# A change to a kernel

A Trainium2 kernel in Tile for eight cores. Each change is traced through the code before it is run; then its result is given, and at the end why.

## The inputs

From the reference program:

~~~python
kernel_name = 'mk_recurrent_d1_jaxref_r4_863e00'
~~~

The reference program's inputs, by name, type and shape, before any split over the cores:

~~~text
L0_attn_src: bfloat16 [4, 2048, 256]
L0_attn_Wq: bfloat16 [256, 1024]
L0_attn_bq: bfloat16 [1024]
L0_attn_Wk: bfloat16 [256, 1024]
L0_attn_bk: bfloat16 [1024]
L0_attn_Wv: bfloat16 [256, 1024]
L0_attn_bv: bfloat16 [1024]
L0_attn_Wo: bfloat16 [1024, 256]
L0_attn_bo: bfloat16 [256]
L0_attn_W1: bfloat16 [256, 1024]
L0_attn_b1: bfloat16 [1024]
L0_attn_W2: bfloat16 [1024, 256]
L0_attn_b2: bfloat16 [256]
L0_attn_g1: bfloat16 [256]
L0_attn_be1: bfloat16 [256]
L0_attn_g2: bfloat16 [256]
L0_attn_be2: bfloat16 [256]
L0_ffn_w_gate: bfloat16 [704, 256]
L0_ffn_w_up: bfloat16 [704, 256]
L0_ffn_w_down: bfloat16 [256, 704]
~~~

## The kernel

This version passes the check below.

~~~python
from contextlib import ExitStack
from concourse import bass, mybir
from concourse.masks import make_identity
F32 = mybir.dt.float32
BF16 = mybir.dt.bfloat16
F16 = mybir.dt.float16
ALU = mybir.AluOpType
ACTF = mybir.ActivationFunctionType
AX = mybir.AxisListType
NT = 8
D = 256
HD = 1024
FF = 1024
INNER = 704
NB = 44
GROUPS = [list(range(8))]
I16 = mybir.dt.int16
def input_shard_spec():
    return {
        "L0_attn_src": (("core_a", "core_b"), "hbm", None),
        "L0_ffn_w_gate": (("core_a", "core_b", "hbm"), None),
        "L0_ffn_w_up": (("core_a", "core_b", "hbm"), None),
        "L0_ffn_w_down": (("core_a", "core_b", "hbm"), None),
    }
def kernel(tc, ins, outs):
    nc = tc.nc
    V, A, P, T, S = nc.vector, nc.scalar, nc.gpsimd, nc.tensor, nc.sync
    src = ins["L0_attn_src"]
    out = outs[0]
    pid = V.partition_id()
    def row(name):
        return ins[name][:].rearrange("(o n) -> o n", o=1)
    with (
        tc.manual_schedule(),
        tc.sbuf_pool(name="const", bufs=1) as cp,
        tc.sbuf_pool(name="work", bufs=2) as wp,
        tc.psum_pool(name="pbig", bufs=2) as pb,
        ExitStack() as es,
    ):
        p1_cm = tc.sbuf_pool(name="p1", bufs=1)
        p1 = p1_cm.__enter__()
        x_sb = cp.tile([128, NT, D], BF16, name="x_sb")
        xv = src.rearrange("a (p t) d -> (a p) t d", p=128)
        S.dma_start(out=x_sb[:, 0:4, :], in_=xv[:, 0:4, :])
        bq1 = p1.tile([32, 2, 32], BF16, name="bq1")
        A.dma_start(out=bq1[:, 0, :], in_=ins["L0_attn_bk"][:].rearrange("(p n) -> p n", p=32))
        A.dma_start(out=bq1[:, 1, :], in_=ins["L0_attn_bq"][:].rearrange("(p n) -> p n", p=32))
        wk = p1.tile([128, 2, HD], BF16, name="wk")
        A.dma_start(out=wk[:], in_=ins["L0_attn_Wk"].rearrange("(k p) n -> p k n", p=128))
        rk = p1.tile([128, HD], BF16, name="rk", tag="rr", bufs=2)
        A.dma_start(out=rk[:], in_=ins["L0_attn_Wk"][255:256, :].to_broadcast([128, HD]))
        S.dma_start(out=x_sb[:, 4:8, :], in_=xv[:, 4:8, :])
        wgu = p1.tile([88, 2, D], BF16, name="wgu")
        S.dma_start(out=wgu[:, 0, :], in_=ins["L0_ffn_w_gate"][:, :])
        S.dma_start(out=wgu[:, 1, :], in_=ins["L0_ffn_w_up"][:, :])
        wd = p1.tile([32, INNER], BF16, name="wd")
        S.dma_start(out=wd[:], in_=ins["L0_ffn_w_down"][:, :])
        wq = p1.tile([128, 2, HD], BF16, name="wq")
        S.dma_start(out=wq[:], in_=ins["L0_attn_Wq"].rearrange("(k p) n -> p k n", p=128))
        rq = p1.tile([128, HD], BF16, name="rq", tag="rr", bufs=2)
        S.dma_start(out=rq[:], in_=ins["L0_attn_Wq"][255:256, :].to_broadcast([128, HD]))
        ident = cp.tile([128, 128], BF16, name="ident")
        make_identity(nc, ident[:])
        mhalf = cp.tile([128, 8], F32, name="mhalf")
        P.memset(mhalf[:], -0.5)
        mone = cp.tile([128, 1], F32, name="mone")
        P.memset(mone[:], -1.0)
        xb = p1.tile([128, NT, D], BF16, name="xb")
        P.memset(xb[:, :, 255:256], 1.0)
        pg_cm = tc.psum_pool(name="pg", bufs=1)
        pg = pg_cm.__enter__()
        zt = cp.tile([128, 512], BF16, name="zt")
        V.memset(zt[:], 0.0)
        def keep_warm(ps, n):
            for _ in range(n):
                T.matmul(ps, zt[:, 0:128], zt[:], start=True, stop=True)
        st6 = cp.tile([128, NT, 6], F32, name="st6")
        mv = cp.tile([128, NT, 2], F32, name="mv")
        rstd = cp.tile([128, NT], F32, name="rstd")
        nmr = cp.tile([128, NT], F32, name="nmr")
        ve = cp.tile([128, NT], F32, name="ve")
        x16 = cp.tile([128, NT, D], F16, name="x16")
        xT = p1.tile([128, 2, 1024], BF16, name="xT")
        def ln0_stats(t0, n):
            bs = slice(t0, t0 + n)
            for t in range(t0, t0 + n):
                V.bn_stats(out=st6[:, t, :], in_=x_sb[:, t, :])
            for t in range(t0, t0 + n):
                V.bn_aggr(out=mv[:, t, :], in_=st6[:, t, :])
            V.tensor_scalar(ve[:, bs], mv[:, bs, 1], 1e-5, None, ALU.add)
            P.tensor_tensor(rstd[:, bs], ve[:, bs], mhalf[:, 0:n], ALU.pow)
        def ln0_xb(t):
            V.tensor_scalar(xb[:, t, 0:255], x_sb[:, t, 0:255], mv[:, t, 0:1], rstd[:, t : t + 1], ALU.subtract, ALU.mult)
        def ln0_xT(t):
            tp = pg.tile([128, 2, 2, 128], BF16, name="tp", tag="pt", bufs=2)
            for i in range(2):
                for k in range(2):
                    T.transpose(tp[:, k, i, :], xb[:, t + i, k * 128 : (k + 1) * 128], ident[:])
            A.copy(xT[:, :, t * 128 : t * 128 + 256], tp[:].rearrange("p k t n -> p k (t n)"))
        def fold(eng, w, r, brow):
            eng.tensor_tensor(w[:, 0, :], w[:, 0, :], r[:], ALU.subtract)
            eng.tensor_tensor(w[0:127, 1, :], w[0:127, 1, :], r[0:127, :], ALU.subtract)
            S.dma_start(out=w[127:128, 1, :], in_=brow)
        kvbd = p1.tile([128, 8, 128], BF16, name="kvbd")
        ksbd = p1.tile([128, 8, 16], BF16, name="ksbd")
        hs1 = p1.tile([128, 16], BF16, name="hs1")
        hsel = p1.tile([128, 8, 128], BF16, name="hsel")
        tmask = p1.tile([128, NT], BF16, name="tmask")
        ones_r = cp.tile([1, 128], BF16, name="ones_r")
        g2h = cp.tile([128, D], BF16, name="g2h")
        be2h = cp.tile([128, D], BF16, name="be2h")
        hqs = [cp.tile([128, 768], BF16, name=f"hq{i}") for i in range(2)]
        onehot = p1.tile([128, 2], BF16, name="onehot")
        ident16 = cp.tile([128, 128], F16, name="ident16")
        def pool_consts():
            P.tensor_copy(ident16[:], ident[:])
            P.memset(onehot[:], 0.0)
            P.affine_select(out=onehot[:], in_=onehot[:], compare_op=ALU.not_equal, fill=1.0, base=-127, pattern=[[0, 2]], channel_multiplier=1)
            V.memset(kvbd[:], 0.0)
            V.memset(ksbd[:], 0.0)
            P.memset(hs1[:], 0.0)
            for q in range(8):
                P.affine_select(out=hs1[:], in_=hs1[:], compare_op=ALU.not_equal, fill=1.0, base=-16 * q, pattern=[[-1, 16]], channel_multiplier=1)
            P.tensor_copy(hsel[:].rearrange("p c (i d) -> p (c i) d", i=2), hs1[:].unsqueeze(2).to_broadcast([128, 16, 64]))
        def pool_consts2():
            P.memset(tmask[:], 1.0)
            P.affine_select(out=tmask[:], in_=tmask[:], compare_op=ALU.is_ge, fill=0.0, base=0, pattern=[[-16, NT]], channel_multiplier=1)
            P.affine_select(out=tmask[:], in_=tmask[:], compare_op=ALU.is_ge, fill=0.0, base=15, pattern=[[16, NT]], channel_multiplier=-1)
            P.memset(ones_r[:], 1.0)
            for h in hqs:
                P.memset(h[:, 704:768], 0.0)
        pool_consts()
        ln0_stats(0, 2)
        V.tensor_scalar(bq1[:], bq1[:], 1.0, None, ALU.add)
        warm = pg.tile([128, 512], F32, name="warm", tag="pt", bufs=2)
        keep_warm(warm[:], 11)
        ln0_stats(2, 2)
        ln0_xb(0)
        ln0_xb(1)
        ln0_xT(0)
        pool_consts2()
        fold(V, wk, rk, bq1[:, 0, :])
        ln0_xb(2)
        ln0_xb(3)
        ln0_xT(2)
        ln0_stats(4, 4)
        wv = p1.tile([128, 2, HD], BF16, name="wv")
        S.dma_start(out=wv[:], in_=ins["L0_attn_Wv"].rearrange("(k p) n -> p k n", p=128))
        rv = p1.tile([128, HD], BF16, name="rv", tag="rr", bufs=2)
        S.dma_start(out=rv[:], in_=ins["L0_attn_Wv"][255:256, :].to_broadcast([128, HD]))
        wo = p1.tile([128, 8, D], BF16, name="wo")
        S.dma_start(out=wo[:], in_=ins["L0_attn_Wo"].rearrange("(c p) n -> p c n", p=128))
        w1 = cp.tile([128, 2, FF], BF16, name="w1")
        S.dma_start(out=w1[:], in_=ins["L0_attn_W1"].rearrange("(k p) n -> p k n", p=128))
        w2 = cp.tile([128, 8, D], BF16, name="w2")
        S.dma_start(out=w2[:], in_=ins["L0_attn_W2"].rearrange("(c p) n -> p c n", p=128))
        def row_bcast(name):
            t = cp.tile([128, D], BF16, name="rb_" + name)
            S.dma_start(out=t[:], in_=row(name).to_broadcast([128, D]))
            return t
        g2_r = row_bcast("L0_attn_g2")
        be2_r = row_bcast("L0_attn_be2")
        bo_1 = cp.tile([1, D], BF16, name="bo_1")
        S.dma_start(out=bo_1[:], in_=row("L0_attn_bo"))
        b2_1 = cp.tile([1, D], BF16, name="b2_1")
        S.dma_start(out=b2_1[:], in_=row("L0_attn_b2"))
        cols = cp.tile([128, 12], BF16, name="cols")
        colf = cp.tile([128, 12], F32, name="colf")
        with nc.allow_non_contiguous_dma(reason="small vectors"):
            S.dma_start(out=cols[:, 0:2], in_=ins["L0_attn_g1"][:].rearrange("(k p) -> p k", p=128))
            S.dma_start(out=cols[:, 2:4], in_=ins["L0_attn_be1"][:].rearrange("(k p) -> p k", p=128))
            S.dma_start(out=cols[:, 4:12], in_=ins["L0_attn_b1"][:].rearrange("(k p) -> p k", p=128))
        GT = p1.tile([128, 2, HD], BF16, name="GT")
        g_ps = [None, None]
        qT = cp.tile([128, 8, 1024], BF16, name="qT")
        def elu1(dst, ps):
            e = wp.tile([128, 1024], BF16, name="e", tag="e")
            A.activation(e[:], ps, ACTF.Exp, bias=mone[:])
            V.scalar_tensor_tensor(dst, e[:], 1.0, ps, ALU.min, ALU.max)
        def k_mm(u):
            h, p = divmod(u, 4)
            kp = pb.tile([128, 2, 512], F32, name="kp", tag="big")
            for i in range(2):
                t = 2 * p + i
                for k in range(2):
                    T.matmul(kp[:, i, :], xT[:, k, t * 128 : (t + 1) * 128], wk[:, k, h * 512 : (h + 1) * 512], start=(k == 0), stop=(k == 1))
            return kp
        def k_elu(kp):
            kb = wp.tile([128, 2, 512], BF16, name="kb", tag="kb")
            elu1(kb[:].rearrange("p i n -> p (i n)"), kp[:].rearrange("p i n -> p (i n)"))
            return kb
        def k_g(u, kb):
            h, p = divmod(u, 4)
            if p == 0:
                g_ps[h] = pg.tile([128, 2, 512], F32, name="g", tag="g")
            for i in range(2):
                for m in range(2):
                    T.matmul(g_ps[h][:, m, :], xb[:, 2 * p + i, m * 128 : (m + 1) * 128], kb[:, i, :], start=(p == 0 and i == 0), stop=(p == 3 and i == 1))
        def g_out(h):
            if h == 0:
                A.copy(GT[:, :, 0:512], g_ps[0][:])
            else:
                A.copy(GT[:, 0, 512:1024], g_ps[1][:, 0, :])
                V.tensor_copy(GT[:, 1, 512:1024], g_ps[1][:, 1, :])
        def scale_of(am, sc, rs, src3):
            return [
                lambda: V.tensor_reduce(am, src3, AX.X, ALU.max, apply_absolute_value=True),
                lambda: V.tensor_scalar(sc, am, 1.0 / 6.0, 1e-12, ALU.mult, ALU.max),
                lambda: V.reciprocal(rs, sc),
            ]
        def round_c(sq, vf):
            A.copy(sq, vf)
        def round_c2(sq):
            return [
                lambda: V.tensor_scalar(sq.bitcast(I16), sq.bitcast(I16), 0x7F80, None, ALU.bitwise_and),
                lambda: V.tensor_scalar(sq, sq, 1.0, 96.0, ALU.max, ALU.mult),
            ]
        def run(*ls):
            ls = [list(l) for l in ls]
            while any(ls):
                for l in ls:
                    if l:
                        l.pop(0)()
        wguq = p1.tile([88, 2, 16, 16], F16, name="wguq")
        wdq = p1.tile([32, 16, NB], BF16, name="wdq")
        class WQ:
            def __init__(self, tag, parts, n, src3, perm):
                nblk = n // 16
                self.parts, self.n, self.nblk, self.src3, self.perm = parts, n, nblk, src3, perm
                self.am = p1.tile([parts, nblk], F32, name="wam" + tag)
                self.sc = p1.tile([parts, nblk], F32, name="wsc" + tag)
                self.rs = p1.tile([parts, nblk], F32, name="wrs" + tag)
                self.v = wp.tile([parts, n], F32, name="wv" + tag, tag="hv")
                self.sq = wp.tile([parts, n], BF16, name="wsq" + tag, tag="hsq")
                self.tb = wp.tile([parts, n], BF16, name="wtb" + tag, tag="htb")
            def s1(self):
                return scale_of(self.am[:], self.sc[:], self.rs[:], self.src3) + [
                    lambda: V.tensor_scalar(self.rs[:], self.rs[:], 1.0 - 2.0 ** -14, None, ALU.mult),
                    lambda: P.tensor_tensor(self.perm(self.v), self.src3, self.rs[:].unsqueeze(2).to_broadcast([self.parts, self.nblk, 16]), ALU.mult),
                ]
            def s2(self):
                return round_c2(self.sq[:]) + [lambda: P.tensor_tensor(self.tb[:], self.v[:], self.sq[:], ALU.add)]
            def s3(self):
                V.tensor_tensor(self.tb[:], self.tb[:], self.sq[:], ALU.subtract)
        qgu = WQ("gu", 88, 512, wgu[:].rearrange("p a (b j) -> p (a b) j", j=16), lambda v: v[:].rearrange("p (a j b) -> p a b j", a=2, j=16))
        qd = WQ("d", 32, INNER, wd[:].rearrange("p (b j) -> p b j", j=16), lambda v: v[:].rearrange("p (j b) -> p b j", j=16))
        wguT = p1.tile([128, 4, 88], F16, name="wguT")
        wdT = p1.tile([128, 6, 32], BF16, name="wdT")
        wguG = p1.tile([128, 8, 4, 88], F16, name="wguG")
        wdG = p1.tile([128, 8, 6, 32], BF16, name="wdG")
        kvx = p1.tile([128, 528], BF16, name="kvx")
        def w_s4():
            qgu.s3()
            qd.s3()
            for a in range(2):
                P.tensor_tensor(
                    wguq[:, a], qgu.tb[:].rearrange("p (a j b) -> p a j b", a=2, j=16)[:, a],
                    qgu.sc[:, a * 16 : a * 16 + 16].unsqueeze(1).to_broadcast([88, 16, 16]), ALU.mult)
            P.tensor_tensor(wdq[:], qd.tb[:].rearrange("p (j b) -> p j b", j=16), qd.sc[:].unsqueeze(1).to_broadcast([32, 16, NB]), ALU.mult)
            P.memset(wdT[:, 5, :], 0.0)
        def w_s5():
            tpw = pg.tile([128, 4, 128], F16, name="tpw", tag="pt", bufs=2)
            wguq_f = wguq[:].rearrange("p a j b -> p a (j b)")
            for a in range(2):
                for k in range(2):
                    T.transpose(tpw[:, a * 2 + k, 0:88], wguq_f[:, a, k * 128 : (k + 1) * 128], ident16[0:88, 0:88])
            A.copy(wguT[:], tpw[:, :, 0:88])
            tpd = pg.tile([128, 6, 32], BF16, name="tpd", tag="pt", bufs=2)
            wdq_f = wdq[:].rearrange("p j b -> p (j b)")
            for c in range(6):
                w = min(128, INNER - c * 128)
                T.transpose(tpd[:w, c, :], wdq_f[:, c * 128 : c * 128 + w], ident[0:32, 0:32])
            A.copy(wdT[:, 0:5, :], tpd[:, 0:5, :])
            A.copy(wdT[0:64, 5, :], tpd[0:64, 5, :])
            with tc.collective(replica_groups=GROUPS, shared_outs=[wguG[:], wdG[:]], sems=2) as cc:
                r0, r1 = cc.sems
                i0 = cc.remote_dma_broadcast_einops(
                    wguG[:].rearrange("p r a n -> p r (a n)"), wguT[:].rearrange("p a n -> p (a n)"),
                    remote_sem=r0, repeat="R p f -> S p R f")
                i1 = cc.remote_dma_broadcast_einops(
                    wdG[:].rearrange("p r c n -> p r (c n)"), wdT[:].rearrange("p c n -> p (c n)"),
                    remote_sem=r1, repeat="R p f -> S p R f")
                cc.wait_inc(r0, i0, acquire=[wguG[:]])
                cc.wait_inc(r1, i1, acquire=[wdG[:]])
        xqT = p1.tile([128, 2, 1024], F16, name="xqT")
        class XQ:
            def __init__(self, t0):
                self.t0 = t0
            def s1(self):
                t0 = self.t0
                self.xf = xf = wp.tile([128, 2, D], F32, name="xf", tag="xf")
                self.am = wp.tile([128, 32], F32, name="xam", tag="xam")
                self.sc = wp.tile([128, 32], F32, name="xsc", tag="xsc")
                self.rs = rs = wp.tile([128, 32], F32, name="xrs", tag="xrs")
                self.sch = wp.tile([128, 32], F16, name="xsch", tag="xsch", bufs=3)
                self.v = v = wp.tile([128, 2, 16, 16], F32, name="xv", tag="xv")
                for t in range(t0, t0 + 2):
                    A.activation(xf[:, t - t0, :], x_sb[:, t, :], ACTF.Identity, bias=nmr[:, t : t + 1], scale=rstd[:, t : t + 1])
                xs = xf[:].rearrange("p t (b j) -> p (t b) j", j=16)
                def mul(t):
                    P.tensor_tensor(
                        v[:, t].rearrange("p j b -> p b j"), xs[:, t * 16 : t * 16 + 16, :],
                        rs[:, t * 16 : t * 16 + 16].unsqueeze(2).to_broadcast([128, 16, 16]), ALU.mult)
                return scale_of(self.am[:], self.sc[:], rs[:], xs) + [
                    lambda: V.tensor_copy(self.sch[:], self.sc[:]), lambda: mul(0), lambda: mul(1),
                    lambda: P.tensor_copy(x16[:, t0 : t0 + 2, :], xf[:]),
                ]
            def s2(self):
                self.sq = wp.tile([128, 512], BF16, name="xsq", tag="xsq")
                self.tb = wp.tile([128, 512], BF16, name="xtb", tag="xtb")
                vf = self.v[:].rearrange("p t j b -> p (t j b)")
                round_c(self.sq[:], vf)
                return round_c2(self.sq[:]) + [lambda: P.tensor_tensor(self.tb[:], vf, self.sq[:], ALU.add)]
            def s3(self):
                tb = self.tb
                xq = wp.tile([128, 2, 256], F16, name="xq", tag="xq")
                def mul(t):
                    V.tensor_tensor(
                        xq[:, t, :].rearrange("p (j b) -> p j b", j=16), tb[:].rearrange("p (t j b) -> p t j b", t=2, j=16)[:, t],
                        self.sch[:, t * 16 : t * 16 + 16].unsqueeze(1).to_broadcast([128, 16, 16]), ALU.mult)
                def tr():
                    self.tp = tp = pm.tile([128, 2, 2, 128], F16, name="tp16", tag="m")
                    for t in range(2):
                        for k in range(2):
                            T.transpose(tp[:, k, t, :], xq[:, t, k * 128 : (k + 1) * 128], ident16[:])
                return [lambda: V.tensor_tensor(tb[:], tb[:], self.sq[:], ALU.subtract), lambda: mul(0), lambda: mul(1), tr]
            def s4(self):
                t0 = self.t0
                A.copy(xqT[:, :, t0 * 128 : t0 * 128 + 256], self.tp[:].rearrange("p k t n -> p k (t n)"))
        xqs = [XQ(2 * i) for i in range(4)]
        def wq_fold():
            fold(P, wq, rq, bq1[:, 1, :])
        def pool_late():
            P.tensor_copy(colf[:], cols[:])
            P.tensor_scalar(g2h[:], g2_r[:], 0.5, 0.0, ALU.mult, ALU.add)
            P.tensor_scalar(be2h[:], be2_r[:], 0.5, 0.0, ALU.mult, ALU.add)
        def wv_fold():
            fold(V, wv, rv, row("L0_attn_bv"))
        def xb_pair(t):
            ln0_xb(t)
            ln0_xb(t + 1)
            ln0_xT(t)
        def nmr_all():
            V.scalar_tensor_tensor(nmr[:], mv[:, :, 0], -1.0, rstd[:], ALU.mult, ALU.mult)
        def w_s2():
            for q in (qgu, qd):
                round_c(q.sq[:], q.v[:])
            run(qgu.s2(), qd.s2())
        def q_mm(c):
            qp = pb.tile([128, 1024], F32, name="qp", tag="big")
            for k in range(2):
                for th in range(2):
                    ts_ = slice(th * 512, th * 512 + 512)
                    T.matmul(qp[:, ts_], wq[:, k, c * 128 : (c + 1) * 128], xT[:, k, ts_], start=(k == 0), stop=(k == 1))
            return qp
        kvG = wp.tile([128, 8, 528], BF16, name="kvG", tag="h1")
        def kv_send():
            ks_ps = pm.tile([128, 8, 2], F32, name="ks", tag="m")
            for c in range(8):
                T.matmul(ks_ps[:, c, :], GT[:, 1, c * 128 : (c + 1) * 128], onehot[:], start=True, stop=True)
            kvp = [pm.tile([128, 4, 128], F32, name="kv", tag="m") for _ in range(2)]
            for c in range(8):
                cs = slice(c * 128, (c + 1) * 128)
                for k in range(2):
                    T.matmul(kvp[c // 4][:, c % 4, :], wv[:, k, cs], GT[:, k, cs], start=(k == 0), stop=(k == 1))
            V.tensor_copy(kvx[:, 512:528].bitcast(F32), ks_ps[:, :, 0])
            for i in range(2):
                dst = kvx[:, i * 256 : i * 256 + 256].rearrange("p (c d) -> p c d", c=4)
                V.tensor_copy(dst[0:64], kvp[i][0:64, :, 0:64])
                A.copy(dst[64:128], kvp[i][64:128, :, 64:128])
            with tc.collective(replica_groups=GROUPS, shared_outs=[kvG[:]], sems=1) as cc:
                (r0,) = cc.sems
                i0 = cc.remote_dma_broadcast_einops(kvG[:], kvx[:], remote_sem=r0, repeat="R p f -> S p R f")
                cc.wait_inc(r0, i0, acquire=[kvG[:]])
        base = nc.vector.snap((pid // 2) * 2)
        M = cp.tile([128, 8, D], BF16, name="M")
        def kv_recv():
            kva = p1.tile([128, 528], BF16, name="kva")
            kvb = p1.tile([128, 528], BF16, name="kvb")
            V.tensor_copy(kva[:], kvG[:, bass.ds(base, 1), :].rearrange("p o f -> p (o f)"))
            V.tensor_copy(kvb[:], kvG[:, bass.ds(base + 1, 1), :].rearrange("p o f -> p (o f)"))
            a3 = kva[:, 0:512].rearrange("p (c d) -> p c d", c=8)
            b3 = kvb[:, 0:512].rearrange("p (c d) -> p c d", c=8)
            ka = kva[:, 512:528].bitcast(F32)
            kb_ = kvb[:, 512:528].bitcast(F32)
            for hh in range(2):
                ps = slice(hh * 64, hh * 64 + 64)
                V.tensor_tensor(kvbd[ps, :, hh * 64 : hh * 64 + 64], a3[ps], b3[ps], ALU.add)
                kd = ksbd[:].rearrange("p c h -> p (c h)")[ps, hh : hh + 127 : 18]
                V.tensor_tensor(kd, ka[ps], kb_[ps], ALU.add)
        def m_mm():
            for c0 in range(0, 8, 2):
                m_ps = pm.tile([128, 2, D], F32, name="mps", tag="m")
                for c in range(2):
                    T.matmul(m_ps[:, c, :], kvbd[:, c0 + c, :], wo[:, c0 + c, :], start=True, stop=True)
                A.copy(M[:, c0 : c0 + 2, :], m_ps[:])
        extras = {
            0: [lambda: xb_pair(4), wq_fold], 1: [lambda: xb_pair(6), nmr_all, lambda: run(qgu.s1())], 2: [lambda: run(qd.s1())],
            3: [lambda: run(xqs[0].s1())], 4: [w_s2, lambda: g_out(0)], 5: [wv_fold, lambda: run(xqs[0].s2())],
            6: [w_s4, lambda: run(xqs[1].s1())], 7: [w_s5],
            8: [kv_send, lambda: run(xqs[1].s2(), xqs[0].s3(), xqs[2].s1())], 9: [xqs[0].s4],
            10: [lambda: run(xqs[2].s2(), xqs[1].s3(), xqs[3].s1()), pool_late], 11: [xqs[1].s4, kv_recv],
            12: [lambda: run(xqs[3].s2(), xqs[2].s3()), m_mm], 13: [xqs[2].s4], 14: [lambda: run(xqs[3].s3())], 15: [xqs[3].s4],
        }
        ups = {}
        def unit_mm(u):
            if u < 16:
                ups[u] = k_mm(u) if u < 8 else q_mm(u - 8)
        unit_mm(0)
        unit_mm(1)
        for u in range(16):
            if u < 8:
                kb = k_elu(ups[u])
                if u == 7:
                    unit_mm(9)
                    k_g(u, kb)
                    g_out(1)
                    w_s5()
                    pg_cm.__exit__(None, None, None)
                    pm = es.enter_context(tc.psum_pool(name="pm", bufs=4))
                    continue
                for f in extras[u]:
                    f()
                unit_mm(u + 2)
                k_g(u, kb)
            else:
                elu1(qT[:, u - 8, :], ups[u][:])
                unit_mm(u + 2)
                warm = pm.tile([128, 512], F32, name="warm", tag="m")
                keep_warm(warm[:], 2)
                for f in extras[u]:
                    f()
        gs = cp.tile([128, NT, D], BF16, name="gs")
        gb = cp.tile([128, NT, D], BF16, name="gb")
        class Tile:
            def __init__(self, t):
                self.t = t
            def gate(self):
                t = self.t
                self.gp = pb.tile([128, 2, 512], F32, name="gp", tag="big")
                self.up = pb.tile([128, 2, 512], F32, name="up", tag="big")
                for a, ps in ((0, self.gp), (1, self.up)):
                    for k in range(2):
                        for hh in range(2):
                            T.matmul(
                                ps[:, hh, 0:352].rearrange("p (r n) -> p r n", r=4), xqT[:, k, t * 128 : (t + 1) * 128],
                                wguG[:, hh * 4 : hh * 4 + 4, a * 2 + k, :], start=(k == 0), stop=(k == 1))
            def silu(self):
                self.sg = wp.tile([128, 2, 352], F32, name="sg", tag="sg")
                A.activation(self.sg[:], self.gp[:, :, 0:352], ACTF.Silu)
            def hscale(self):
                hf = wp.tile([128, 2, 352], F32, name="hf", tag="hf")
                am = wp.tile([128, NB], F32, name="ham", tag="ham")
                sc = wp.tile([128, NB], F32, name="hsc", tag="hsc")
                rs = wp.tile([128, NB], F32, name="hrs", tag="hrs")
                self.scb = wp.tile([128, NB], BF16, name="hscb", tag="hscb", bufs=3)
                self.v = wp.tile([128, 16, NB], F32, name="hv", tag="hv")
                V.tensor_tensor(hf[:], self.sg[:], self.up[:, :, 0:352], ALU.mult)
                h3 = hf[:].rearrange("p a (b j) -> p (a b) j", j=16)
                return scale_of(am[:], sc[:], rs[:], h3) + [
                    lambda: V.tensor_copy(self.scb[:], sc[:]),
                    lambda: P.tensor_tensor(self.v[:].rearrange("p j b -> p b j"), h3, rs[:].unsqueeze(2).to_broadcast([128, NB, 16]), ALU.mult),
                ]
            def cvt(self):
                self.sq = wp.tile([128, INNER], BF16, name="hsq", tag="hsq")
                round_c(self.sq[:], self.v[:].rearrange("p j b -> p (j b)"))
            def rnd(self):
                self.tb = wp.tile([128, INNER], BF16, name="htb", tag="htb")
                return round_c2(self.sq[:]) + [
                    lambda: P.tensor_tensor(self.tb[:], self.v[:].rearrange("p j b -> p (j b)"), self.sq[:], ALU.add)]
            def hq(self):
                tb = self.tb
                self.q = hqs[self.t % 2]
                return [lambda: V.tensor_tensor(tb[:], tb[:], self.sq[:], ALU.subtract), lambda: V.tensor_tensor(
                    self.q[:, 0:704].rearrange("p (j b) -> p j b", j=16), tb[:].rearrange("p (j b) -> p j b", j=16),
                    self.scb[:].unsqueeze(1).to_broadcast([128, 16, NB]), ALU.mult)]
            def tr(self):
                self.tp = pm.tile([128, 6, 128], BF16, name="tph", tag="m")
                for c in range(6):
                    T.transpose(self.tp[:, c, :], self.q[:, c * 128 : c * 128 + 128], ident[:])
            def hTc(self):
                self.hT = wp.tile([128, 6, 128], BF16, name="hT", tag="hT")
                A.copy(self.hT[:], self.tp[:])
            def down(self):
                self.fp = pm.tile([128, D], F32, name="fp", tag="m")
                for c in range(6):
                    T.matmul(self.fp[:].rearrange("p (r n) -> p r n", r=8), self.hT[:, c, :], wdG[:, :, c, :], start=(c == 0), stop=(c == 5))
            def tanh(self):
                self.th = wp.tile([128, D], F32, name="th", tag="th")
                A.activation(self.th[:], self.fp[:], ACTF.Tanh, scale=0.5)
            def gg(self):
                t = self.t
                g = wp.tile([128, D], BF16, name="gg", tag="gg", bufs=3)
                V.scalar_tensor_tensor(g[:], self.th[:], 1.0, self.fp[:], ALU.add, ALU.mult)
                V.tensor_tensor(gs[:, t, :], g[:], g2h[:], ALU.mult)
                P.tensor_tensor(gb[:, t, :], g[:], be2h[:], ALU.mult)
                P.tensor_tensor(gb[:, t, :], gb[:, t, :], x_sb[:, t, :], ALU.add)
        tiles = [Tile(t) for t in range(NT)]
        zT = p1.tile([128, NT, 128], BF16, name="zT")
        zTf = zT[:].rearrange("p t n -> p (t n)")
        def z_den():
            den = pm.tile([128, NT, 16], F32, name="den", tag="m")
            for t in range(NT):
                for c in range(8):
                    T.matmul(den[:, t, :], qT[:, c, t * 128 : (t + 1) * 128], ksbd[:, c, :], start=(c == 0), stop=(c == 7))
            zf = p1.tile([128, 128], F32, name="zf")
            zb = p1.tile([128, 128], BF16, name="zb")
            V.tensor_scalar(zf[:], den[:].rearrange("p t h -> p (t h)"), 1e-6, None, ALU.add)
            V.reciprocal(zf[:], zf[:])
            V.tensor_copy(zb[:], zf[:])
            ztp = pm.tile([128, 128], BF16, name="ztp", tag="m")
            T.transpose(ztp[:], zb[:], ident[:])
            V.tensor_tensor(zT[:], ztp[:].unsqueeze(1).to_broadcast([128, NT, 128]), tmask[:].unsqueeze(2).to_broadcast([128, NT, 128]), ALU.mult)
        def z_chunk(c):
            zs = wp.tile([128, 1024], BF16, name="zs", tag="e")
            for th in range(2):
                ts_ = slice(th * 512, th * 512 + 512)
                zp = pm.tile([128, 512], F32, name="zp", tag="m")
                T.matmul(zp[:], hsel[:, c, :], zTf[:, ts_], start=True, stop=True)
                A.copy(zs[:, ts_], zp[:])
            V.tensor_tensor(qT[:, c, :], qT[:, c, :], zs[:], ALU.mult)
        x1Ts = [cp.tile([128, 2, 512], BF16, name=f"x1T{i}") for i in range(2)]
        def ln_stats(ps, n, tag):
            s6 = wp.tile([128, n, 6], F32, name="s6", tag="s6" + tag)
            m2 = wp.tile([128, n, 2], F32, name="m2", tag="m2" + tag)
            rs2 = wp.tile([128, n], F32, name="rs2", tag="rs2" + tag)
            for i in range(n):
                V.bn_stats(out=s6[:, i, :], in_=ps[i])
                V.bn_aggr(out=m2[:, i, :], in_=s6[:, i, :])
            V.tensor_scalar(rs2[:], m2[:, :, 1], 1e-5, None, ALU.add)
            P.tensor_tensor(rs2[:], rs2[:], mhalf[:, 0:n], ALU.pow)
            return m2, rs2
        class Pair:
            def __init__(self, t0):
                self.t0 = t0
            def mm(self):
                self.ao = pm.tile([128, 2, D], F32, name="ao", tag="m")
                for i in range(2):
                    tt = self.t0 + i
                    ao = self.ao[:, i, :]
                    T.matmul(ao, ident16[:], x16[:, tt, :], start=True, stop=False)
                    T.matmul(ao, ones_r[:], bo_1[:], start=False, stop=False)
                    for c in range(8):
                        T.matmul(ao, qT[:, c, tt * 128 : (tt + 1) * 128], M[:, c, :], start=False, stop=(c == 7))
            def stats(self):
                self.m2, self.rs2 = ln_stats([self.ao[:, i, :] for i in range(2)], 2, "a")
            def norm(self):
                self.xh = []
                for i in range(2):
                    xh = wp.tile([128, D], BF16, name="xh", tag="xh", bufs=4)
                    V.tensor_scalar(xh[:], self.ao[:, i, :], self.m2[:, i, 0:1], self.rs2[:, i : i + 1], ALU.subtract, ALU.mult)
                    self.xh.append(xh)
            def tr(self):
                self.tp = pm.tile([128, 2, 2, 128], BF16, name="tpx", tag="m")
                for i in range(2):
                    for k in range(2):
                        T.transpose(self.tp[:, k, i, :], self.xh[i][:, k * 128 : (k + 1) * 128], ident[:])
            def evac(self):
                t0 = self.t0
                o = (t0 % 4) * 128
                for k in range(2):
                    A.activation(
                        x1Ts[t0 // 4][:, k, o : o + 256], self.tp[:, k].rearrange("p i n -> p (i n)"), ACTF.Identity,
                        bias=colf[:, 2 + k : 3 + k], scale=colf[:, k : k + 1])
        pairs = [Pair(2 * i) for i in range(4)]
        ZCH = {1: [0, 1, 2], 2: [3, 4, 5], 3: [6, 7]}
        h1s = {}
        def hp_mm(g, c):
            if c == 0:
                h1s[g] = wp.tile([128, 8, 512], BF16, name="h1", tag="h1")
            hp = pm.tile([128, 512], F32, name="hp", tag="m")
            for k in range(2):
                T.matmul(hp[:], w1[:, k, c * 128 : (c + 1) * 128], x1Ts[g][:, k, :], start=(k == 0), stop=(k == 1))
            A.activation(h1s[g][:, c, :], hp[:], ACTF.Gelu, bias=colf[:, 4 + c : 5 + c])
        def y_mm(yp, tt):
            g = tt // 4
            tk = slice((tt % 4) * 128, (tt % 4 + 1) * 128)
            T.matmul(yp, ones_r[:], b2_1[:], start=True, stop=False)
            for k in range(2):
                T.matmul(yp[:, k * 128 : (k + 1) * 128], x1Ts[g][:, k, tk], ident[:], start=False, stop=False)
            for c in range(8):
                T.matmul(yp, h1s[g][:, c, tk], w2[:, c, :], start=False, stop=(c == 7))
        def hps(g, c0):
            return [lambda c=c: hp_mm(g, c) for c in range(c0, c0 + 4)]
        FFN = {8: hps(0, 0), 9: hps(0, 4), 10: hps(1, 0), 11: hps(1, 4)}
        def at(l, i):
            return l[i] if 0 <= i < len(l) else None
        for s in range(12):
            t0, t1, t2, t3, t4 = (at(tiles, s - i) for i in range(5))
            p, p2 = at(pairs, s - 4), at(pairs, s - 5)
            if t4:
                t4.tanh()
            if t3:
                t3.hTc()
            if t0:
                t0.gate()
                t0.silu()
            if t1:
                t1.cvt()
            if t4:
                t4.gg()
            if t3:
                t3.down()
            if p:
                p.mm()
            if p2:
                p2.norm()
                p2.tr()
                p2.evac()
            run(t2.hq() if t2 else [], t0.hscale() if t0 else [], t1.rnd() if t1 else [])
            if s == 0:
                z_den()
            for c in ZCH.get(s, []):
                z_chunk(c)
            if t2:
                t2.tr()
            if p:
                p.stats()
            for f in FFN.get(s, []):
                f()
        p1_cm.__exit__(None, None, None)
        p3 = es.enter_context(tc.sbuf_pool(name="p3", bufs=1))
        ov = out.rearrange("a (h p t) d -> p (a h) t d", h=2, p=128)
        evs = [p3.tile([128, 8, 2, D], BF16, name=f"ev{i}") for i in range(4)]
        with tc.collective(replica_groups=GROUPS, shared_outs=[e[:] for e in evs], sems=4) as cc:
            def finish_pair(i, yp):
                m2, rs2 = ln_stats([yp[:, j, :] for j in range(2)], 2, "y")
                mine = wp.tile([128, 2, D], BF16, name="mine", tag="mine")
                for j in range(2):
                    tt = 2 * i + j
                    rr = wp.tile([128, D], BF16, name="rr2", tag="rr2")
                    V.tensor_scalar(rr[:], yp[:, j, :], m2[:, j, 0:1], rs2[:, j : j + 1], ALU.subtract, ALU.mult)
                    V.tensor_tensor(rr[:], rr[:], gs[:, tt, :], ALU.mult)
                    V.tensor_tensor(mine[:, j, :], rr[:], gb[:, tt, :], ALU.add)
                i0 = cc.remote_dma_broadcast_einops(
                    evs[i][:].rearrange("p r t d -> p r (t d)"), mine[:].rearrange("p t d -> p (t d)"),
                    remote_sem=cc.sems[i], repeat="R p f -> S p R f")
                cc.wait_inc(cc.sems[i], i0, acquire=[evs[i][:]])
                S.dma_start(out=ov[:, :, 2 * i : 2 * i + 2, :], in_=evs[i][:])
            for t in range(8):
                if t % 2 == 0:
                    yp = pb.tile([128, 2, D], F32, name="yp", tag="big")
                y_mm(yp[:, t % 2, :], t)
                if t % 2 == 1:
                    finish_pair(t // 2, yp)
~~~

## The check

Each version is built for the chip and then run in the instruction-level simulator with its race detector on. The run must end, and the outputs must be finite and agree with the reference within bounds. A version can fail by a data race, a semaphore race, a deadlock, NaN or inf, wrong values, a read of memory that it has not written, or a refusal by the build. The simulator fills memory that was never written with NaN and refuses most reads of bytes that still belong to an earlier tile. Tile gives a tile its slot at its first write; tiles of one tag take their slots in the order in which the code first writes them, while other ready work may be reordered; a deadlock over slots is found when the kernel is built.

## Change 1, to the kernel above

~~~diff
--- before.py
+++ after.py
@@ -46,9 +46,11 @@
         A.dma_start(out=bq1[:, 0, :], in_=ins["L0_attn_bk"][:].rearrange("(p n) -> p n", p=32))
         A.dma_start(out=bq1[:, 1, :], in_=ins["L0_attn_bq"][:].rearrange("(p n) -> p n", p=32))
         wk = p1.tile([128, 2, HD], BF16, name="wk")
-        A.dma_start(out=wk[:], in_=ins["L0_attn_Wk"].rearrange("(k p) n -> p k n", p=128))
         rk = p1.tile([128, HD], BF16, name="rk", tag="rr", bufs=2)
-        A.dma_start(out=rk[:], in_=ins["L0_attn_Wk"][255:256, :].to_broadcast([128, HD]))
+        for h in range(2):
+            hs = slice(h * 512, h * 512 + 512)
+            A.dma_start(out=wk[:, :, hs], in_=ins["L0_attn_Wk"].rearrange("(k p) n -> p k n", p=128)[:, :, hs])
+            A.dma_start(out=rk[:, hs], in_=ins["L0_attn_Wk"][255:256, hs].to_broadcast([128, 512]))
         S.dma_start(out=x_sb[:, 4:8, :], in_=xv[:, 4:8, :])
         wgu = p1.tile([88, 2, D], BF16, name="wgu")
         S.dma_start(out=wgu[:, 0, :], in_=ins["L0_ffn_w_gate"][:, :])
@@ -97,10 +99,10 @@
                 for k in range(2):
                     T.transpose(tp[:, k, i, :], xb[:, t + i, k * 128 : (k + 1) * 128], ident[:])
             A.copy(xT[:, :, t * 128 : t * 128 + 256], tp[:].rearrange("p k t n -> p k (t n)"))
-        def fold(eng, w, r, brow):
-            eng.tensor_tensor(w[:, 0, :], w[:, 0, :], r[:], ALU.subtract)
-            eng.tensor_tensor(w[0:127, 1, :], w[0:127, 1, :], r[0:127, :], ALU.subtract)
-            S.dma_start(out=w[127:128, 1, :], in_=brow)
+        def fold(eng, w, r, brow, hs=slice(0, HD)):
+            eng.tensor_tensor(w[:, 0, hs], w[:, 0, hs], r[:, hs], ALU.subtract)
+            eng.tensor_tensor(w[0:127, 1, hs], w[0:127, 1, hs], r[0:127, hs], ALU.subtract)
+            S.dma_start(out=w[127:128, 1, hs], in_=brow)
         kvbd = p1.tile([128, 8, 128], BF16, name="kvbd")
         ksbd = p1.tile([128, 8, 16], BF16, name="ksbd")
         hs1 = p1.tile([128, 16], BF16, name="hs1")
@@ -139,10 +141,11 @@
         ln0_xb(1)
         ln0_xT(0)
         pool_consts2()
-        fold(V, wk, rk, bq1[:, 0, :])
+        fold(V, wk, rk, bq1[0:16, 0, :], slice(0, 512))
         ln0_xb(2)
         ln0_xb(3)
         ln0_xT(2)
+        fold(V, wk, rk, bq1[16:32, 0, :], slice(512, HD))
         ln0_stats(4, 4)
         wv = p1.tile([128, 2, HD], BF16, name="wv")
         S.dma_start(out=wv[:], in_=ins["L0_attn_Wv"].rearrange("(k p) n -> p k n", p=128))
@@ -173,10 +176,12 @@
         GT = p1.tile([128, 2, HD], BF16, name="GT")
         g_ps = [None, None]
         qT = cp.tile([128, 8, 1024], BF16, name="qT")
-        def elu1(dst, ps):
-            e = wp.tile([128, 1024], BF16, name="e", tag="e")
-            A.activation(e[:], ps, ACTF.Exp, bias=mone[:])
-            V.scalar_tensor_tensor(dst, e[:], 1.0, ps, ALU.min, ALU.max)
+        es_ = {}
+        def exp1(u, ps):
+            es_[u] = wp.tile([128, 1024], BF16, name="e", tag="e")
+            A.activation(es_[u][:], ps, ACTF.Exp, bias=mone[:])
+        def elu1(u, dst, ps):
+            V.scalar_tensor_tensor(dst, es_.pop(u)[:], 1.0, ps, ALU.min, ALU.max)
         def k_mm(u):
             h, p = divmod(u, 4)
             kp = pb.tile([128, 2, 512], F32, name="kp", tag="big")
@@ -185,10 +190,6 @@
                 for k in range(2):
                     T.matmul(kp[:, i, :], xT[:, k, t * 128 : (t + 1) * 128], wk[:, k, h * 512 : (h + 1) * 512], start=(k == 0), stop=(k == 1))
             return kp
-        def k_elu(kp):
-            kb = wp.tile([128, 2, 512], BF16, name="kb", tag="kb")
-            elu1(kb[:].rearrange("p i n -> p (i n)"), kp[:].rearrange("p i n -> p (i n)"))
-            return kb
         def k_g(u, kb):
             h, p = divmod(u, 4)
             if p == 0:
@@ -354,7 +355,8 @@
                     T.matmul(qp[:, ts_], wq[:, k, c * 128 : (c + 1) * 128], xT[:, k, ts_], start=(k == 0), stop=(k == 1))
             return qp
         kvG = wp.tile([128, 8, 528], BF16, name="kvG", tag="h1")
-        def kv_send():
+        kvt = []
+        def kv_mm():
             ks_ps = pm.tile([128, 8, 2], F32, name="ks", tag="m")
             for c in range(8):
                 T.matmul(ks_ps[:, c, :], GT[:, 1, c * 128 : (c + 1) * 128], onehot[:], start=True, stop=True)
@@ -363,6 +365,9 @@
                 cs = slice(c * 128, (c + 1) * 128)
                 for k in range(2):
                     T.matmul(kvp[c // 4][:, c % 4, :], wv[:, k, cs], GT[:, k, cs], start=(k == 0), stop=(k == 1))
+            kvt.extend([ks_ps, kvp])
+        def kv_send():
+            ks_ps, kvp = kvt
             V.tensor_copy(kvx[:, 512:528].bitcast(F32), ks_ps[:, :, 0])
             for i in range(2):
                 dst = kvx[:, i * 256 : i * 256 + 256].rearrange("p (c d) -> p c d", c=4)
@@ -394,42 +399,50 @@
                 for c in range(2):
                     T.matmul(m_ps[:, c, :], kvbd[:, c0 + c, :], wo[:, c0 + c, :], start=True, stop=True)
                 A.copy(M[:, c0 : c0 + 2, :], m_ps[:])
+        pm = None
+        def swap_psum():
+            nonlocal pm
+            pg_cm.__exit__(None, None, None)
+            pm = es.enter_context(tc.psum_pool(name="pm", bufs=4))
         extras = {
-            0: [lambda: xb_pair(4), wq_fold], 1: [lambda: xb_pair(6), nmr_all, lambda: run(qgu.s1())], 2: [lambda: run(qd.s1())],
-            3: [lambda: run(xqs[0].s1())], 4: [w_s2, lambda: g_out(0)], 5: [wv_fold, lambda: run(xqs[0].s2())],
-            6: [w_s4, lambda: run(xqs[1].s1())], 7: [w_s5],
-            8: [kv_send, lambda: run(xqs[1].s2(), xqs[0].s3(), xqs[2].s1())], 9: [xqs[0].s4],
-            10: [lambda: run(xqs[2].s2(), xqs[1].s3(), xqs[3].s1()), pool_late], 11: [xqs[1].s4, kv_recv],
-            12: [lambda: run(xqs[3].s2(), xqs[2].s3()), m_mm], 13: [xqs[2].s4], 14: [lambda: run(xqs[3].s3())], 15: [xqs[3].s4],
+            0: [wq_fold], 1: [nmr_all, lambda: run(qgu.s1())], 2: [lambda: run(qd.s1())],
+            3: [lambda: run(xqs[0].s1())], 4: [lambda: g_out(0), w_s2], 5: [wv_fold, lambda: run(xqs[0].s2())],
+            6: [w_s4, lambda: run(xqs[1].s1())], 7: [],
+            8: [lambda: g_out(1), w_s5, swap_psum, kv_mm], 9: [lambda: run(xqs[1].s2(), xqs[0].s3()), kv_send],
+            10: [xqs[0].s4], 11: [lambda: run(xqs[1].s3()), pool_late],
+            12: [xqs[1].s4, lambda: run(xqs[2].s1())], 13: [kv_recv], 14: [lambda: run(xqs[2].s2())], 15: [],
         }
         ups = {}
         def unit_mm(u):
             if u < 16:
                 ups[u] = k_mm(u) if u < 8 else q_mm(u - 8)
+        def unit_ps(u):
+            return ups[u][:].rearrange("p i n -> p (i n)") if u < 8 else ups[u][:]
         unit_mm(0)
         unit_mm(1)
+        exp1(0, unit_ps(0))
         for u in range(16):
+            if u < 15:
+                exp1(u + 1, unit_ps(u + 1))
             if u < 8:
-                kb = k_elu(ups[u])
+                if u < 2:
+                    xb_pair(4 + 2 * u)
+                kb = wp.tile([128, 2, 512], BF16, name="kb", tag="kb")
+                elu1(u, kb[:].rearrange("p i n -> p (i n)"), unit_ps(u))
                 if u == 7:
-                    unit_mm(9)
                     k_g(u, kb)
-                    g_out(1)
-                    w_s5()
-                    pg_cm.__exit__(None, None, None)
-                    pm = es.enter_context(tc.psum_pool(name="pm", bufs=4))
-                    continue
-                for f in extras[u]:
-                    f()
+                    unit_mm(u + 2)
+                else:
+                    unit_mm(u + 2)
+                    k_g(u, kb)
+            else:
+                elu1(u, qT[:, u - 8, :], unit_ps(u))
                 unit_mm(u + 2)
-                k_g(u, kb)
-            else:
-                elu1(qT[:, u - 8, :], ups[u][:])
-                unit_mm(u + 2)
-                warm = pm.tile([128, 512], F32, name="warm", tag="m")
-                keep_warm(warm[:], 2)
-                for f in extras[u]:
-                    f()
+                if u > 8:
+                    warm = pm.tile([128, 512], F32, name="warm", tag="m")
+                    keep_warm(warm[:], 2)
+            for f in extras[u]:
+                f()
         gs = cp.tile([128, NT, D], BF16, name="gs")
         gb = cp.tile([128, NT, D], BF16, name="gb")
         class Tile:
@@ -582,6 +595,10 @@
                 T.matmul(yp, h1s[g][:, c, tk], w2[:, c, :], start=False, stop=(c == 7))
         def hps(g, c0):
             return [lambda c=c: hp_mm(g, c) for c in range(c0, c0 + 4)]
+        LATE = {
+            0: [lambda: run(xqs[2].s3()), lambda: run(xqs[3].s1())], 1: [xqs[2].s4, lambda: run(xqs[3].s2()), m_mm],
+            2: [lambda: run(xqs[3].s3())], 3: [xqs[3].s4],
+        }
         FFN = {8: hps(0, 0), 9: hps(0, 4), 10: hps(1, 0), 11: hps(1, 4)}
         def at(l, i):
             return l[i] if 0 <= i < len(l) else None
@@ -608,6 +625,8 @@
                 p2.tr()
                 p2.evac()
             run(t2.hq() if t2 else [], t0.hscale() if t0 else [], t1.rnd() if t1 else [])
+            for f in LATE.get(s, []):
+                f()
             if s == 0:
                 z_den()
             for c in ZCH.get(s, []):
~~~

### Trace

1. Hunks in diff order.
 - Wk load: `wk` and `rk` arrive in column halves, four DMAs on the ACT queue.
 - `fold`: gains `hs`. The wk fold is split in two, with bias rows `bq1[0:16]` and `bq1[16:32]`; the second half goes after `ln0_xT(2)`.
 - `elu1` is split: `exp1(u)` fills an `e` tile (work pool, 2 slots) kept in `es_`, and `elu1` pops it. `k_elu` is removed.
 - `kv_send` is split into `kv_mm` (three `m` PSUM tiles) and `kv_send`, linked by `kvt`.
 - `swap_psum` closes `pg` and opens `pm` through `nonlocal`.
 - `extras` is rescheduled and runs at the end of each trip.
 - Loop body: exp runs one unit ahead, `xb_pair` is inline for u<2, `unit_mm` precedes `k_g` except at u=7, and warm matmuls run for u>8.
 - `LATE`: the remaining XQ stages and `m_mm` move into trips s=0..3.

2. Wk halves. For h=0 the source is `[128,2,512]` and so is `wk[:, :, 0:512]`. The `rk` source `[1,512]` is broadcast to `[128,512]`. h=1 covers 512:1024, so every byte of both tiles is written. The folds subtract `r[:, hs]` from both k slabs, with row 127 of slab 1 left to the DMA. That row has 512 elements, and `bq1[0:16, 0, :]` has 16*32=512. `bq1` was loaded with "(p n) -> p n", p=32, so partitions 0..15 hold columns 0..511 and 16..31 hold 512..1023. The `+1.0` on `bq1` is traced before the first fold. Shapes and values agree.

3. Is `wk` fully folded before use? `k_mm(0)` and `k_mm(1)` are traced after both folds. `rv` is the third `rr` tile and takes `rk`'s slot; its DMA is traced after the second fold, the last reader of `rk`. `wq_fold` and `wv_fold` use the default `slice(0, HD)`, which is the old region. Closed.

4. exp one ahead: can two `e` slots hold it? Before the loop, e0 is written. At u=0, e1 is written, then `elu1(0)` reads e0. At u=1, e2 needs e0's slot, whose reader is already traced. At u=7, e8 needs e6, read at u=6. At u=14, e15 needs e13, read at u=13; u=15 writes none and pops e15. Each `exp1(u+1)` reads `ups[u+1]`, produced by `unit_mm(u+1)` in trip u-1, or before the loop for 0 and 1. In particular `unit_mm(9)` stands in trip 7 and `exp1(9)` in trip 8.

5. The `big` tag has two slots of two banks each. `unit_mm(u+2)` needs the slot of `ups[u]`, whose readers `exp1(u)` and `elu1(u)` both precede it in code. `unit_ps` flattens the 3-D kp and passes the 2-D qp through. No `ups` tile outlives its slot.

6. xT and xb. `unit_mm(2)` at u=0 reads tokens t=4,5, filled by `xb_pair(4)` earlier in that trip. `unit_mm(3)` at u=1 reads t=6,7 from `xb_pair(6)`. `k_g(2)` and `k_g(3)` read the same `xb` blocks later. `q_mm(0)`, at u=6, reads all of xT plus `wq` folded in extras 0. All producers come first.

7. The `g` tag has one slot, and here an order flips. At u=4, `k_g(4)` executes `g_ps[h] = pg.tile(... tag="g")` and writes it, while `lambda: g_out(0)`, the last reader of `g_ps[0]`, is traced afterwards in `extras[4]`. Does this deadlock? PE at u=4 runs `unit_mm(6)`, then the first matmul into the new g, which waits for the old one's release. That release needs `A.copy(GT[:, :, 0:512], g_ps[0][:])`. Ahead of it on ACT stand `exp1(5)` (input from trip 3) and the xf activations of `xqs[0].s1` (inputs nmr, rstd, x_sb). The copy itself needs `k_g(3)`, already ahead of the blocked PE instruction. Nothing on ACT before the copy needs `k_g(4)`. The wait goes PE to ACT to earlier PE, with no cycle; slots are taken at the first write and a release counts every accessor. `g_out(0)` reads `g_ps[0]` by index, so the new object does not replace it. This closes on queue contents, with some residual risk in how the build places the slot.

8. End of the K phase. At u=7, `k_g(7)` stops both g banks, then `unit_mm(9)`. At u=8: `exp1(9)`, `elu1(8)`, `unit_mm(10)`, then `g_out(1)`, `w_s5` with `pg` still open, `swap_psum`, `kv_mm`. `w_s5` runs once and follows `w_s4` of trip 6. `pm = None` is a local of `kernel`, so `nonlocal pm` is legal and the closures see the new pool. Banks are 4 for pb plus 4 for pg, then 4 for pm: 8. The `u > 8` guard keeps `pm.tile` from being called on None at u=8.

9. `m` slots around kv. After u=8 there are ks and two kv: three live. The warm tile at u=9 takes the fourth. In extras 9, `xqs[0].s3` `tr` needs a fifth: the warm slot is free once its matmuls end. If the slot taken were ks's instead, its release is the V copy in `kv_send`, and no V instruction before that copy waits for the transposes. After `kv_send`, only tp16 is held, read at u=10 by `xqs[0].s4`. At u=11 tp16 of pair 1 is written, read at u=12 with one warm tile between. No shortage appears.

10. kv data. `kv_mm` reads GT after `g_out(1)` and `wv` after `wv_fold` (u=5). `kv_send` fills all 528 columns of `kvx` on both partition halves. The collective acquires `kvG`, and `kv_recv` at u=13 reads it. The collectives keep their order, w then kv, on every core. `kv_recv` precedes both `z_den` (ksbd) and `m_mm` (kvbd).

11. XQ stages. Pair 0: s1 at 3, s2 at 5, s3 at 9, s4 at 10. Pair 1: 6, 9, 11, 12. Pair 2: 12, 14, s=0, s=1. Pair 3: s=0, 1, 2, 3. The two-slot xv, xsq and xtb: pair 2's v reuses pair 0's after its s2; pair 3's xsq at s=1 reuses pair 1's after u=11. `sch` has three slots, and pair 0's is done by u=9.

12. Are the late results in time? `gate` for tile 4 runs at s=4 and needs `xqs[2].s4` from s=1; tile 6 at s=6 needs `xqs[3].s4` from s=3. Tiles 0..3 use pairs 0 and 1. `Pair.mm` first runs at s=4; M comes from `m_mm` at s=1, the last `z_chunk` at s=3, and x16 of pair 3 at s=0. `colf` and `g2h` come at u=11.

13. `m` slots in LATE. At s=0 tp16 is held while den and ztp pass: three at most. At s=1 `xqs[2].s4` frees it before the four `m_ps`. At s=2 tp16 of pair 3 and later tph are held while zp tiles pass, each freed by an ACT copy. At s=3 tph is read by `hTc` first, then fp joins tp16, freed in LATE 3. Four slots suffice.

14. Weighing: no stale read, missing writer or slot cycle was found. The riskiest new access is `k_g(4)` writing the single-slot `g` before `g_out(0)` is traced; it closes because `A.copy(GT[:, :, 0:512], g_ps[0][:])` depends only on earlier PE work and sits behind nothing that waits on `k_g(4)`. A pass is the expected outcome; a slot deadlock there is the main alternative.

Verdict before the run: it passes the check (chance of passing: 82 in 100).

### Result

The version passed the check.

## Why change 1 passed

A near version read memory that it had not written, or went out of bounds:

~~~text
concourse.bass_interp.WorkerFailure: Worker process crashed during simulation: 1 (exit code 1), 2 (exit code 1), 3 (exit code 1), 4 (exit code 1), 5 (exit code 1), 6 (exit code 1), 7 (exit code 1), 8 (exit code 1)
Worker 1 raised RuntimeError: Attempt to read data for sbuf tensor xT_153 (id: 25) accessed memory that's uninitialized
(The other workers' errors are in this exception's `raised`, and on stderr.)
~~~

From that version to this one:

~~~diff
--- before.py
+++ after.py
@@ -406,5 +406,5 @@
             pm = es.enter_context(tc.psum_pool(name="pm", bufs=4))
         extras = {
-            0: [lambda: xb_pair(4), wq_fold], 1: [lambda: xb_pair(6), nmr_all, lambda: run(qgu.s1())], 2: [lambda: run(qd.s1())],
+            0: [wq_fold], 1: [nmr_all, lambda: run(qgu.s1())], 2: [lambda: run(qd.s1())],
             3: [lambda: run(xqs[0].s1())], 4: [lambda: g_out(0), w_s2], 5: [wv_fold, lambda: run(xqs[0].s2())],
             6: [w_s4, lambda: run(xqs[1].s1())], 7: [],
@@ -426,4 +426,6 @@
                 exp1(u + 1, unit_ps(u + 1))
             if u < 8:
+                if u < 2:
+                    xb_pair(4 + 2 * u)
                 kb = wp.tile([128, 2, 512], BF16, name="kb", tag="kb")
                 elu1(u, kb[:].rearrange("p i n -> p (i n)"), unit_ps(u))
~~~

The place that could most easily break is `xT`. `unit_mm(u + 2)` now stands before the `extras` loop in each trip. At u=0 it calls `k_mm(2)`, where p=2 and t=4,5, so the matmuls read `xT` columns 512 to 767. Only `xb_pair(4)`, through `ln0_xT(4)`, writes those columns. At u=1, `k_mm(3)` reads columns 768 to 1023, which `xb_pair(6)` writes. The line `xb_pair(4 + 2 * u)` under `if u < 2` stands ahead of `unit_mm(u + 2)`, so the copy into `xT` is traced before the matmul and becomes its dependency.

The near version kept `xb_pair(4)` and `xb_pair(6)` in `extras`, which run after `unit_mm`. Its message, "sbuf tensor xT_153 ... accessed memory that's uninitialized", names the tensor but not the reader; the likely first reader is `k_mm(2)` at u=0.

The rule comes from the code and the message: dependencies follow the order in which accesses are traced, so a read traced before its only writer has nothing to wait for. In the kernel before the change, the `extras` loop ran ahead of `unit_mm(u + 2)`, which protected the same `xb_pair` entries. Behaviour on a chip was not run.

The trace in hindsight. The forecast was right. Step 6 decided it: it placed `xb_pair(4)` and `xb_pair(6)` ahead of `unit_mm(2)` and `unit_mm(3)`, the very order whose loss broke the near version.

Step 13 is false where it says "tp16 of pair 3 and later tph are held while zp tiles pass". `tph` is written by `t2.tr()` after the z chunks of s=2 and read by `hTc` before those of s=3, so only tp16 is held across the zp tiles of s=2.

The pass settles the doubt of step 7: `k_g(4)` ahead of `g_out(0)` on the single `g` slot does not deadlock. It also settles the `m` slot counts of steps 9 and 13.

To carry over. When a software-pipelined loop moves its next-unit matmul ahead of a list of deferred stages, check for each trip whether a deferred stage is the only writer of what that matmul reads, and that it is still traced first.
